# A change to a kernel

A Trainium2 kernel in raw Bass. Each change is traced through the code before it is run; then its result is given, and at the end why.

## The kernel

This version passes the check below. Parts that the changes do not touch are left out, as marked.

~~~python
import math
from contextlib import ExitStack
import numpy as np
import concourse.bass as bass
from concourse import mybir
F32 = mybir.dt.float32
BF16 = mybir.dt.bfloat16
F16 = mybir.dt.float16
I32 = mybir.dt.int32
ALU = mybir.AluOpType
ACT = mybir.ActivationFunctionType
AX = mybir.AxisListType.X
P = 128
# ... lines 14 to 17 left out
class Sizes:
    def __init__(self, x, dst, Wk, Wa, w_time):
        self.N, self.IN = x.shape
        self.E = dst.shape[0]
        self.T, _, self.PROJ = Wk.shape
# ... lines 23 to 35 left out
        self.CE = self.E // P
# ... lines 37 to 39 left out
        self.CT = -(-(self.CE + (self.REST > 0)) // (2 * self.SG)) * 2 * self.SG
        used = (self.E + self.NO * (2 * P - 1)) // (2 * P) * 2
        self.G = 8
        self.NT = -(-used // (2 * self.G)) * 2 * self.G
# ... lines 44 to 52 left out
        self.REC = 8
        self.ONE, self.OWN, self.LO, self.SRC, self.SLOT = 3, 4, 5, 6, 7
        self.SC = self.VW
        self.SLOTC = self.SC + self.H + 1
# ... lines 57 to 63 stand in the diff
    n = [0]
    def link(ins):
        n[0] += 1
        ins.then_inc(sem, 1)
        eng.wait_ge(sem, base + n[0])
    return link, n
def bc(ap, axis, count):
    shape = list(ap.shape)
    shape.insert(axis, count)
    return ap.unsqueeze(axis).broadcast_to(shape)
class Scope:
    held = []
    def __init__(self, nc, ctx, tag):
        self.nc, self.ctx, self.tag = nc, ctx, tag
    def sb(self, name, shape, dt=F32):
        return self.ctx.enter_context(self.nc.sbuf_tensor(f"{self.tag}_{name}", shape, dt))
    def pb(self, name, shape=(P, 512), dt=F32):
        return self.ctx.enter_context(self.nc.psum_tensor(f"{self.tag}_{name}", list(shape), dt))
    def far(self, name, shape, dt=F32):
        return self.ctx.enter_context(self.nc.sbuf_tensor(f"{self.tag}_{name}", shape, dt, side="right"))
    def sem(self, name):
        self.held.append(self.nc.alloc_semaphore(f"{self.tag}_{name}"))
        return self.held[-1]
    @classmethod
    def retire(cls, nc):
        nc.clear_and_free_semaphores(cls.held)
        cls.held = []
        nc.all_engine_barrier()
def constants(nc, k, S):
    with ExitStack() as ctx:
        s = Scope(nc, ctx, "const")
        ramp_i = s.sb("ramp_i", [P, P], I32)
        s_pool = s.sem("pool")
        s_dve = s.sem("dve")
        block = ctx.enter_context(nc.Block())
        @block.gpsimd
        def _(pool):
            link, _ = chain(pool, s_pool)
            link(nc.gpsimd.memset(k.ident[:], 0.0))
            link(nc.gpsimd.affine_select(out=k.ident[:], in_=k.ident[:], compare_op=ALU.not_equal, fill=1.0,
                                         base=0, pattern=[[-1, P]], channel_multiplier=1))
            link(nc.gpsimd.iota(ramp_i[:], pattern=[[1, P]], base=0, channel_multiplier=0))
            link(nc.gpsimd.memset(k.ones[:], 1.0))
            link(nc.gpsimd.affine_select(out=k.below[:], in_=k.ones[:], compare_op=ALU.is_gt, fill=0.0,
                                         base=0, pattern=[[1, P]], channel_multiplier=-1))
        @block.vector
        def _(dve):
            link, _ = chain(dve, s_dve)
            dve.wait_ge(s_pool, 3)
            link(nc.vector.tensor_copy(k.ident_b[:], k.ident[:]))
            link(nc.vector.tensor_copy(k.ramp[:], ramp_i[:]))
            link(nc.vector.tensor_copy(k.ramp16[:], bc(k.ramp[:], 2, 16)))
# ... lines 116 to 125 left out
def group_nodes(nc, k, S, ntype, slots, w, *params):
    T, NO, CN, NTT, N = S.T, S.NO, S.CN, S.NTT, S.N
    RN = N - CN * P
    per = 512 // NO
    parts = [(t, min(t + per, T)) for t in range(0, T, per)]
    with ExitStack() as ctx:
# ... lines 132 to 135 left out
        one = s.sb("one", [P, T, NO])
# ... lines 137 to 144 left out
        inval = s.sb("inval", [P, NO])
# ... lines 146 to 149 left out
        s_ids, s_ty, s_none, s_in, s_n, s_dve, s_one, s_sum, s_addr, s_scat, s_out = [
            s.sem(n) for n in ("ids", "ty", "none", "in", "n", "dve", "one", "sum", "addr", "scat", "out")]
        block = ctx.enter_context(nc.Block())
        NIN = 16 * ((CN > 0) + (RN > 0))
        @block.sync
        def _(sp):
            sp.wait_ge(s_ty, 1)
            if CN:
                sp.dma_start(ty[:, 0:CN], ntype[0:CN * P].rearrange("(p c) -> p c", p=P)).then_inc(s_in, 16)
            if RN:
                sp.dma_start(ty[0:RN, CN:CN + 1], ntype[CN * P:N].unsqueeze(1)).then_inc(s_in, 16)
            sp.wait_ge(s_none, 1)
            sp.dma_start(slots.rearrange("(p c) o -> p (c o)", p=P), none[:]).then_inc(s_n, 16)
            sp.wait_ge(s_scat, 16 * NO)
            sp.dma_start(k.nodes[:], slots.rearrange("(p c) o -> p (c o)", p=P)).then_inc(s_out, 16)
            sp.wait_ge(s_out, 16)
        @block.scalar
        def _(act):
            projection_weights(nc, k, S, w, *params)
        @block.gpsimd
        def _(pool):
            last_slot = nc.gpsimd.to_reg(P * NTT - 1)
            if CN:
                nc.gpsimd.iota(ids[:, 0:CN], pattern=[[1, CN]], base=0, channel_multiplier=CN).then_inc(s_ids, 1)
            if RN:
                nc.gpsimd.iota(ids[:, CN:NO], pattern=[[0, 1]], base=CN * P, channel_multiplier=1).then_inc(s_ids, 1)
            pool.wait_ge(s_n, 16)
            pool.wait_ge(s_addr, 1)
            pool.wait_ge(s_ids, (CN > 0) + (RN > 0))
            for c in range(NO):
                nc.gpsimd.indirect_dma_start(slots, bass.IndirectOffsetOnAxis(addr[:, c:c + 1], 0), ids[:, c:c + 1], None,
                                             bounds_check=last_slot, oob_is_err=False).then_inc(s_scat, 16)
            pool.wait_ge(s_scat, 16 * NO)
        @block.tensor
        def _(pe):
            pe.wait_ge(s_one, 1)
            for n, (a, b) in enumerate(parts):
                w = (b - a) * NO
                x = one[:, a:b, :].rearrange("p t c -> p (t c)")
                nc.tensor.matmul(pB[n][:, 0:w], k.below[:], x, start=True, stop=True)
                last = nc.tensor.matmul(pC[n][:, 0:w], k.ones[:], x, start=True, stop=True)
            last.then_inc(s_sum, 1)
# ... lines 192 to 233 left out
    _, types = nc.values_load_multi_w_load_instructions(
        k.ttype[0:1, bass.ds(n * S.B, S.B)], engines=[eng.engine], min_val=0, max_val=S.T - 1,
        skip_runtime_bounds_check_because="a tile's type")
# ... lines 237 to 244 left out
def project(nc, k, S, x, w, table, joint):
    H, DK, PROJ, T, KC, B, NBT, N, IN = S.H, S.DK, S.PROJ, S.T, S.KC, S.B, S.NBT, S.N, S.IN
    TAIL = PROJ - (H - 1) * DK
    WN, QO = S.TW, S.KW
    RB = 4
    RK = 3
    with ExitStack() as ctx:
# ... lines 252 to 258 left out
        s_wq, s_clr, s_xT, s_xTc, s_p, s_kv, s_turn, s_dve, s_x = [
            s.sem(n) for n in ("wq", "clr", "xT", "xTc", "p", "kv", "turn", "dve", "x")]
        s_g = [s.sem(f"g{h}") for h in range(RB)]
        s_sc = [s.sem(f"sc{h}") for h in range(RK)]
        block = ctx.enter_context(nc.Block())
        @block.sync
        def _(sp):
            sp.dma_start(joint[:, S.OUT:], x).then_inc(s_x, 16)
            for h in range(RK):
                sp.wait_ge(s_sc[h], 16 * B * ((NBT + RK - 1 - h) // RK))
            sp.wait_ge(s_x, 16)
        @block.gpsimd
        def _(pool):
            last_node = nc.gpsimd.to_reg(N - 1)
            def gathers(n):
# ... lines 274 to 276 left out
                for j in range(B):
                    nc.gpsimd.indirect_dma_start(xr[n % RB][:, j, :], None, x,
                                                 bass.IndirectOffsetOnAxis(k.nodes[:, n * B + j:n * B + j + 1], 0),
                                                 bounds_check=last_node, oob_is_err=False).then_inc(s_g[n % RB], 16)
# ... lines 281 to 286 left out
            for n in range(NBT):
                if n + RB - 1 < NBT:
                    gathers(n + RB - 1)
                for j in range(B):
                    pool.wait_ge(s_kv, n * B + j + 1)
                    pool.sem_inc(s_turn, 1)
                    nc.gpsimd.indirect_dma_start(table, bass.IndirectOffsetOnAxis(k.nodes[:, n * B + j:n * B + j + 1], 0), kv[n % RK][:, j, :], None,
                                                 bounds_check=last_node, oob_is_err=False).then_inc(s_sc[n % RK], 16)
# ... lines 295 to 323 left out
        def _(act):
            for n in range(NBT):
                for j in range(2):
                    act.wait_ge(s_xT, 2 * n + j + 1)
                    if n >= 2:
                        act.wait_ge(s_p, (n - 1) * B)
                    nc.scalar.activation(xT[n % 2][:, 2 * j:2 * j + 2, :], pT[n % 2][j][:], ACT.Copy).then_inc(s_xTc, 1)
# ... lines 331 to 359 left out
def sort_edges(nc, k, S, src, dst, edge_attr, recs, otile1, bys, far, e, table, w_time, b_time):
    CT, SG, NO = S.CT, S.SG, S.NO
    with ExitStack() as ctx:
        s = Scope(nc, ctx, "sort")
        tails = s.sb("tails", [1, S.NO], I32)
        own = s.sb("own", [P, 2, CT])
        piece = s.sb("piece", [P, 2, 2, CT], BF16)
        inval = s.sb("inval", [P, CT])
# ... lines 368 to 379 left out
def count_owners(nc, k, S, src, dst, edge_attr, recs, otile1, tails, own, piece, inval, ln, ramp_hi, oh_lo, oh_hi, tri, sel, block4, base):
    CT, CE, REST, SG, NO, NT = S.CT, S.CE, S.REST, S.SG, S.NO, S.NT
    NG = CT // SG
    LN = S.LN
    TC = -(-NT // 4)
    assert TC <= 512
    with ExitStack() as ctx:
# ... lines 387 to 402 left out
        s_in, s_ea, s_dve, s_c, s_oh, s_h, s_hc, s_o, s_oc, s_ot, s_rec, s_pad, s_prep = [
            s.sem(n) for n in ("in", "ea", "dve", "c", "oh", "h", "hc", "o", "oc", "ot", "rec", "pad", "prep")]
        block = ctx.enter_context(nc.Block())
        @block.sync
        def _(sp):
            sp.wait_ge(s_c, 1)
            for d, a in enumerate((dst, src)):
                sp.dma_start(raw[:, d, 0:CE], a[0:CE * P].rearrange("(p c) -> p c", p=P)).then_inc(s_in, 16)
                if REST:
                    sp.dma_start(raw[0:REST, d, CE:CE + 1], a[CE * P:].unsqueeze(1)).then_inc(s_in, 16)
            sp.wait_ge(s_c, 2)
            sp.dma_start(ea[:, 0:CE, :], edge_attr[0:CE * P, :].rearrange("(p c) f -> p c f", p=P)).then_inc(s_ea, 16)
# ... lines 415 to 421 stand in the diff
            sp.wait_ge(s_hc, 3)
            sp.dma_start(otile1, otile[1][:]).then_inc(s_pad, 16)
            sp.wait_ge(s_pad, 144)
        @block.scalar
        def _(act):
            act.wait_ge(s_ea, 32 if REST else 16)
            nc.scalar.activation(ln[:], ea[:, :, 0:3], ACT.Ln, bias=1.0)
        @block.gpsimd
        def _(pool):
            link, _ = chain(pool, s_prep)
            link(nc.gpsimd.iota(ramp_ti[:], pattern=[[1, NT]], base=0, channel_multiplier=0))
            link(nc.gpsimd.affine_select(out=tri[:], in_=k.ones[:], compare_op=ALU.is_gt, fill=0.0,
                                         base=0, pattern=[[-1, P]], channel_multiplier=1))
            link(nc.gpsimd.memset(sel[:], 0.0))
            for q in range(8):
                for off in (0, 16):
                    for t in range(4):
                        link(nc.gpsimd.affine_select(out=sel[:, q, :], in_=sel[:, q, :], compare_op=ALU.not_equal, fill=1.0,
                                                     base=-(q // 4 * 32 + off + q % 4 * 4 + t), pattern=[[0, P]], channel_multiplier=1))
            link(nc.gpsimd.memset(block4[:], 0.0))
            for r in range(0, 64, 4):
                link(nc.gpsimd.affine_select(out=block4[:], in_=block4[:], compare_op=ALU.not_equal, fill=1.0,
                                             base=-r, pattern=[[-1, 4], [0, P]], channel_multiplier=1))
        @block.vector
        def _(dve):
            link, _ = chain(dve, s_dve)
            nc.vector.memset(raw[:, :, CE:CT], 100 * P).then_inc(s_c, 1)
            nc.vector.memset(ea[:, CE:CT, :], 0.0).then_inc(s_c, 1)
# ... lines 450 to 455 left out
            link(nc.vector.tensor_scalar(st[:, 0, :], k.ramp[:, 0:NO], float(P), None, ALU.mult))
            link(nc.vector.tensor_copy(ramp_hi[:], bc(st[:, 0, :], 2, SG)))
            dve.wait_ge(s_in, 64 if REST else 32)
            link(nc.vector.tensor_copy(own[:], raw[:]))
# ... lines 460 to 466 stand in the diff
                    one_hots(nc, S, k, oh_lo, oh_hi, piece, ramp_hi, par, (2 * i + par) * SG).then_inc(s_oh, 1)
            dve.wait_ge(s_h, NG + 1)
# ... lines 469 to 472 left out
            for d in range(2):
                dve.wait_ge(s_o, d + 1)
                link(nc.vector.tensor_copy(st[:, 4, :], pO[1][:, 0:NO]))
                link(nc.vector.tensor_scalar(sti[:], st[:, 4, :], float(2 * P - 1), None, ALU.add))
# ... lines 477 to 487 left out
                nc.vector.tensor_scalar(ge[:], ramp_ti[:], stc[0:NO, d:d + 1], None, ALU.is_ge).then_inc(s_oc, 1)
# ... lines 489 to 517 left out
def place_edges(nc, k, S, recs, bys, e, table, w_time, b_time, tails, own, piece, inval, ln, ramp_hi, oh_lo, oh_hi, tri, sel, block4, base):
    CT, SG, NO, NT, REC, LN = S.CT, S.SG, S.NO, S.NT, S.REC, S.LN
# ... lines 520 to 522 left out
    with ExitStack() as ctx:
# ... lines 524 to 526 left out
        rec = s.sb("rec", [P, 2, SG, REC])
        rows = s.sb("rows", [64, 2, 4, P], BF16)
        t_lo = s.sb("t_lo", [P, 2, LN, P], F16)
        whole = s.sb("whole", [P, 2, LO])
# ... lines 531 to 544 left out
        s_stage, s_oh, s_rowp, s_rows, s_tps, s_tlo, s_l, s_selr, s_addr, s_link, s_turn, s_rec, s_whole = [
            s.sem(n) for n in ("stage", "oh", "rowp", "rows", "tps", "tlo", "l", "selr", "addr", "link", "turn", "rec", "whole")]
        s_b, s_eq, s_cnt, s_cur, s_low = [[s.sem(f"{n}{d}") for d in range(2)] for n in ("b", "eq", "cnt", "cur", "low")]
        s_scat = [s.sem(f"scat{p}") for p in range(2)]
# ... lines 549 to 553 left out
        block = ctx.enter_context(nc.Block())
# ... lines 555 to 672 left out
        def _(dve):
# ... lines 674 to 697 left out
            def body(g, par, i, more):
                link, n_link = chain(dve, s_link, g * PER)
                for u in range(U):
# ... lines 701 to 715 left out
                    nc.vector.tensor_tensor(prod[:, u % 2], pL[u % 2][:, 0:LO].rearrange("p (t o) -> p t o", t=LN),
                                            oh_hi[:, par, d, :, half * LN:(half + 1) * LN].rearrange("p o t -> p t o"),
                                            ALU.mult).then_inc(s_selr, 1)
# ... lines 719 to 723 left out
                link(nc.vector.scalar_tensor_tensor(out=slot_i[:], in0=found[:, par], scalar=4.0, in1=below[:, par], op0=ALU.mult, op1=ALU.add))
                nc.vector.tensor_scalar(slot_l[:], slot_i[:], P - 1, None, ALU.bitwise_and)
                link(nc.vector.tensor_scalar(slot_i[:], slot_i[:], 7, None, ALU.logical_shift_right))
                link(nc.vector.scalar_tensor_tensor(out=slot[:], in0=slot_l[:], scalar=float(NT), in1=slot_i[:], op0=ALU.mult, op1=ALU.add))
                dve.wait_ge(s_scat[par], i * (16 * SG))
                link(nc.vector.tensor_tensor(addr[:, par], slot[:], bc(inval[:, bass.ds(g * SG, SG)], 1, 2), ALU.add))
                nc.vector.tensor_copy(rec[:, par, :, S.SLOT].bitcast(I32), addr[:, par, 1, :]).then_inc(s_addr, 1)
                assert n_link[0] == PER, n_link
# ... lines 732 to 746 stand in the diff
def ring(j, size):
    return j % size
def turn_of(i, j, size, period):
    return (period // size) * i + j // size
def exchange(nc, k, S, e, table, recs, spill, mid, runs, bys):
    NT, G, DK, PROJ, TD, H, NO, N, RC, REC = S.NT, S.G, S.DK, S.PROJ, S.TD, S.H, S.NO, S.N, S.RC, S.REC
# ... lines 753 to 758 left out
    HG = G // 2
# ... lines 760 to 762 left out
    R = 3
    PER = 12
    TAIL = NS - NS // PER * PER
    NOW = S.NOW
    assert TAIL >= 4
    with ExitStack() as ctx:
# ... lines 769 to 772 left out
        pb = [s.sb(f"pb{n}", [P, G, RC]) for n in range(R)]
        rec = [s.sb(f"rec{n}", [P, G, REC]) for n in range(4)]
        at = [s.sb(f"at{n}", [P, G, H + 1]) for n in range(2)]
        of = [s.sb(f"of{n}", [P, G], I32) for n in range(R)]
# ... lines 777 to 786 left out
        (s_oh, s_ot, s_otc, s_gat, s_ev, s_own, s_att, s_dve, s_sco, s_turn, s_lob, s_of, s_lt, s_ltc, s_sin, s_sinv, s_q) = [
            s.sem(n) for n in ("oh", "ot", "otc", "gat", "ev", "own", "att", "dve", "sco", "turn", "lob", "of",
                               "lt", "ltc", "sin", "sinv", "q")]
        s_u, s_tu, s_fr, s_as = [[s.sem(f"{n}{h}") for h in range(2)] for n in ("u", "tu", "fr", "as")]
# ... lines 791 to 797 stand in the diff
                    step(PER * i + j, i, j, 4)
            for j in range(TAIL):
                step(NS - TAIL + j, NS // PER, j, TAIL - 1 - j)
        @block.sync
        def _(sp):
            def records(n, j):
                q = ring(j, 4)
                sp.dma_start(rec[q][:], recs_v[:, bass.ds(n * G, G), :]).then_inc(s_rec[q], 16)
            for n in range(4):
                records(n, n)
            def step(n, i, j, left):
# ... lines 809 to 815 left out
                sp.dma_start(runs[:, bass.ds(n * G, G), :], at[h][:]).then_inc(s_as[h], 16)
                sp.wait_ge(s_sco, n + 1)
                sp.dma_start(mid[:, bass.ds(n * G + NOW, S.LATER), :], pb[q][:, NOW:G, :]).then_inc(s_mid[q], 16)
# ... lines 819 to 821 left out
            for q in range(R):
                sp.wait_ge(s_v[q], 16 * (-(-(NS - q) // R)))
# ... lines 824 to 830 stand in the diff
                pool.wait_ge(s_of, n + 1)
                pool.wait_ge(s_v[q], 16 * turn_of(i, j, R, PER))
# ... lines 833 to 840 stand in the diff
                for t in range(NOW):
                    forward(nc, S, pb[q], t, bys, last_slot).then_inc(s_fwd[q], 16)
# ... lines 843 to 850 left out
            for q in range(R):
                pool.wait_ge(s_fwd[q], 16 * NOW * (-(-(NS - q) // R)))
        @block.scalar
        def _(act):
            def lows(n, i, j):
# ... lines 856 to 858 left out
                nc.scalar.activation(lob[ring(j, 2)][:], rec[q][:, :, S.LO], ACT.Copy).then_inc(s_lob, 1)
            def sources(n, i, j):
                q = ring(j, R)
                act.wait_ge(s_row[q], 16 * G * turn_of(i, j, R, PER))
                nc.scalar.activation(of[q][:], rec[ring(j, 4)][:, :, S.SRC], ACT.Copy).then_inc(s_of, 1)
            def owners(n, i, j):
                h, q, r = ring(j, 2), ring(j, 4), ring(j, R)
                act.wait_ge(s_mid[r], 16 * turn_of(i, j, R, PER))
                act.wait_ge(s_fwd[r], 16 * NOW * turn_of(i, j, R, PER))
# ... lines 868 to 870 left out
                nc.scalar.activation(at[h][:, :, H:H + 1], rec[q][:, :, S.OWN:S.OWN + 1], ACT.Copy).then_inc(s_own, 1)
# ... lines 872 to 932 left out
        def _(pe):
# ... lines 934 to 949 left out
            def gathers(n, j):
                _, tiles = nc.values_load_multi_w_load_instructions(
# ... lines 952 to 974 left out
        def _(dve):
# ... lines 976 to 982 left out
            def parts_of_turns(n):
                dve.wait_ge(s_sinv, n)
                for u in range(2):
                    dve.wait_ge(s_tu[u], n + 1)
                    part = frac[:, u * HG:(u + 1) * HG, :]
                    nc.vector.scalar_tensor_tensor(out=part, in0=part, scalar=MAGIC, in1=pU[u],
                                                   op0=ALU.subtract, op1=ALU.subtract).then_inc(s_fr[u], 1)
            def step(n, i, j, left):
# ... lines 991 to 1008 left out
                link(nc.vector.tensor_tensor(rk, rk, bc(pQ[0][:], 2, H), ALU.mult))
                nc.vector.tensor_reduce(at[h][:, :, 0:H], rk, op=ALU.add, axis=AX).then_inc(s_att, 1)
                link(nc.vector.tensor_tensor(ck, ck, bc(pQ[1][:], 2, H), ALU.mult))
# ... lines 1012 to 1015 left out
            parts_of_turns(0)
            rounds(dve, step)
# ... lines 1018 to 1023 stand in the diff
    SCALE = 1.0 / math.sqrt(S.DK)
    with ExitStack() as ctx:
        s = Scope(nc, ctx, f"soft{d}")
# ... lines 1027 to 1030 left out
        run = s.sb("run", [SPn, C + 1])
# ... lines 1032 to 1034 left out
        keep = s.sb("keep", [H, 2, P])
        carry = s.sb("carry", [H, P + 2])
        cin = s.sb("cin", [SPn, H])
        zero = s.sb("zero", [P, P])
        pE = s.pb("pE")
# ... lines 1040 to 1049 stand in the diff
        @block.sync
        def _(sp):
            kv = keys.rearrange("t e -> (t e)")
            sp.wait_ge(s_k, 1)
            sp.dma_start(key[:, 1:C + 1], kv[0:SPn * C].rearrange("(p c) -> p c", p=SPn)).then_inc(s_in, 16)
            if SPn > 1:
                with nc.allow_non_contiguous_dma(reason="one word of each partition"):
                    sp.dma_start(key[1:SPn, 0:1], kv[0:SPn * C].rearrange("(p c) -> p c", p=SPn)[0:SPn - 1, C - 1:C]).then_inc(s_in, 16)
                    sp.dma_start(key[0:SPn - 1, C + 1:C + 2], kv[0:SPn * C].rearrange("(p c) -> p c", p=SPn)[1:SPn, 0:1]).then_inc(s_in, 16)
            for h in range(H):
                sp.dma_start(a[:, h, :].rearrange("p (t e) -> p t e", e=P),
                             att_d[0:SPn * TP, h, :].rearrange("(p t) e -> p t e", p=SPn)).then_inc(s_a, 16)
# ... lines 1062 to 1073 left out
        def _(pe):
            for f in range(2):
                pe.wait_ge(s_c, f + 1)
                nc.tensor.transpose(pE[0:H, f * P:f * P + SPn], ends[:, f, :], k.ident[0:SPn, 0:SPn]).then_inc(s_t, 1)
            for n in range(2):
                pe.wait_ge(s_c, 3 + n)
                nc.tensor.transpose(pE[0:H, 0:SPn], ends[:, 2, :], k.ident[0:SPn, 0:SPn]).then_inc(s_t, 1)
                pe.wait_ge(s_e, n + 1)
                src = carry[:, 0:SPn] if n % 2 == 0 else carry[:, 2:SPn + 2]
# ... lines 1083 to 1104 stand in the diff
        @block.vector
        def _(dve):
# ... lines 1107 to 1112 left out
            link(nc.vector.tensor_scalar(low[:], run[:, 0:C], -LOW, LOW, ALU.mult, ALU.add))
# ... lines 1114 to 1120 left out
            def scans(n, back, data0, src, dst, form, first, op0, op1):
# ... lines 1122 to 1130 left out
                nc.vector.tensor_tensor_scan(at(carry[:, 1:SPn + 1]), at(keep[:, form, 0:SPn]), at(pE[0:H, 0:SPn]), first, op0, op1).then_inc(s_e, 1)
# ... lines 1132 to 1136 left out
            def last_of_run(n):
                for h in range(H):
                    last = nc.vector.tensor_tensor(m[:, h, :], m[:, h, :], stop[:], ALU.mult)
                link(last)
                scans(n, True, run[:, 1:C + 1], m, v, 1, 0.0, ALU.mult, ALU.add)
            scans(0, False, low[:], a, m, 0, LOW, ALU.add, ALU.max)
# ... lines 1143 to 1149 stand in the diff
    key = s.sb("key", [P, NB * 32])
    lo_i = s.sb("lo_i", [P, NT], I32)
    keyT = s.sb("keyT", [P, NK, P])
    attT = s.sb("attT", [P, NB, P])
# ... lines 1154 to 1159 stand in the diff
    def width(n):
        return min(P, NB * 32 - n * P)
    @block.sync
    def _(sp):
        if load is not None:
            sp.dma_start(crd[:], load).then_inc(s_r, 16)
        for n, bs in enumerate(keyed):
            sp.wait_ge(s_kc, n + 1)
            for b in bs:
                sp.dma_start(keys[b * P:b * P + width(b), :], keyT[0:width(b), b, :]).then_inc(s_o, 16)
        v = att_d.rearrange("(b t) h e -> (t h) b e", t=32)
        for n, bs in enumerate(loads):
            sp.wait_ge(s_c, n + 1)
            sp.dma_start(v[:, bs[0]:bs[0] + len(bs), :], attT[:, bs[0]:bs[0] + len(bs), :]).then_inc(s_o, 16)
        sp.wait_ge(s_o, 16 * (NK + len(loads)))
    @block.vector
    def _(dve):
        if load is not None:
            dve.wait_ge(s_r, 16)
        if NB * 32 > NT:
            nc.vector.memset(key[:, NT:NB * 32], -1.0)
            nc.vector.memset(att[:, NT:NB * 32, :], 0.0)
        nc.vector.tensor_copy(key[:, 0:NT], crd[:, :, H]).then_inc(s_key, 1)
        nc.vector.tensor_copy(att[:, 0:NT, :], crd[:, :, 0:H]).then_inc(s_sp, 1)
        link, _ = chain(dve, s_dve)
        link(nc.vector.tensor_copy(lo_i[:], crd[:, :, H]))
        link(nc.vector.tensor_scalar(lo_i[:], lo_i[:], P - 1, None, ALU.bitwise_and))
        link(nc.vector.tensor_scalar(k.lo[:], crd[:, :, H], 0.0, PAD_LO, ALU.is_lt, ALU.mult))
        nc.vector.tensor_tensor(k.lo[:], k.lo[:], lo_i[:], ALU.add)
    @block.tensor
    def _(pe):
        pe.wait_ge(s_key, 1)
        for n, bs in enumerate(keyed):
            if n >= 2:
                pe.wait_ge(s_kc, n - 1)
            for j, b in enumerate(bs):
                last = nc.tensor.transpose(pK[n % 2][0:width(b), j, :], key[:, b * P:b * P + width(b)], k.ident[:])
            last.then_inc(s_kt, 1)
        pe.wait_ge(s_sp, 1)
        for n, bs in enumerate(loads):
            if n >= 2:
                pe.wait_ge(s_c, n - 1)
# ... lines 1202 to 1209 stand in the diff
                last = nc.scalar.activation(keyT[0:width(b), b, :], pK[n % 2][0:width(b), j, :], ACT.Copy)
            last.then_inc(s_kc, 1)
# ... lines 1212 to 1224 stand in the diff
        def _(sp):
            sp.dma_start(alT[:], alpha_d.rearrange("(b t) h e -> (t h) b e", t=32)).then_inc(s_i, 16)
            if tiles is not None:
                sp.dma_start(tiles[:], of).then_inc(s_o, 16)
                sp.wait_ge(s_o, 16)
        @block.tensor
        def _(pe):
            pe.wait_ge(s_i, 16)
            for n, bs in enumerate(loads):
                if n >= 2:
                    pe.wait_ge(s_c, n - 1)
# ... lines 1236 to 1243 stand in the diff
                                     pA[n % 2][:, 0:len(bs), :].rearrange("p b e -> p (b e)"), ACT.Copy).then_inc(s_c, 1)
def aggregate(nc, k, S, s2, d, rows_v, head, al, total, crd=None, mid=None, bys=None):
    NT, G, DK, H, VW, NO = S.NT, S.G, S.DK, S.H, S.VW, S.NO
    NS = NT // G
    AW = VW + H
    HG = G // 2
    row = [s2.sb(f"row{n}", [P, G, AW]) for n in range(4)]
    WT = G if bys is not None else G - 2
    oh = [s2.sb(f"oh{n}", [P, G, P]) for n in range(2)]
# ... lines 1253 to 1257 left out
    s_v = [s2.sem(f"v{n}") for n in range(4)]
    s_w, s_p, s_add, s_oh, s_neg, s_off, s_den, s_al, s_x = [s2.sem(n) for n in ("w", "p", "add", "oh", "neg", "off", "den", "al", "x")]
    s_wp = s2.sem("wp")
    block = s2.ctx.enter_context(nc.Block())
    SKIP = S.AHEAD if bys is not None else 0
    if bys is not None:
        pb = [s2.sb(f"pb{n}", [P, S.LATER, S.RC]) for n in range(4)]
        s_pb, s_sc = [[s2.sem(f"{n}{j}") for j in range(4)] for n in ("pb", "sc")]
        s_turn = s2.sem("turn")
        s_f = s2.sem("f")
# ... lines 1268 to 1274 left out
    def load(eng, n, j):
        eng.dma_start(row[j][:, :, 0:VW], rows_v[:, bass.ds(n * G, G), 0:VW]).then_inc(s_v[j], 16)
    @block.gpsimd
    def _(pool):
        if bys is not None:
            last_slot = nc.gpsimd.to_reg(P * S.NT - 1)
            with pool.Fori(0, (NS - SKIP) // 4) as i:
                for j in range(4):
                    pool.wait_ge(s_pb[j], 16 * (i + 1))
                    pool.sem_inc(s_turn, 1)
                    for t in range(S.LATER):
                        forward(nc, S, pb[j], t, bys, last_slot).then_inc(s_sc[j], 16)
        else:
            def step(n, j, i, left):
                pool.wait_ge(s_v[j], 16 * (i + 1))
                r = row[j][:, WT:G, head:head + H * DK].rearrange("p t (h f) -> p t h f", h=H)
                nc.gpsimd.tensor_tensor(r, r, bc(al[:, bass.ds(n * G + WT, G - WT), :], 3, DK), ALU.mult).then_inc(s_wp, 1)
            rounds(pool, step)
# ... lines 1293 to 1314 left out
    def _(pe):
        def step(n, j, i, left):
            h = j % 2
            pe.wait_ge(s_oh, n + 1)
            pe.wait_ge(s_w, n + 1)
            pe.wait_ge(s_al, n + 1)
            if bys is None:
                pe.wait_ge(s_wp, n + 1)
            for t in range(G):
                if t % 2 == 0:
                    pe.wait_ge(s_add, n * HG + t // 2 + 1)
                last = nc.tensor.matmul(pS[j % SETS * HG + t // 2][:, 0:AW], oh[h][:, t, :], row[j][:, t, :],
                                        start=(t % 2 == 0), stop=(t % 2 == 1))
                if t % 2:
                    last.then_inc(s_p, 1)
        rounds(pe, step)
# ... lines 1331 to 1349 left out
    def _(dve):
# ... lines 1351 to 1361 left out
        def add(n, j):
            _, tiles = nc.values_load_multi_w_load_instructions(
# ... lines 1364 to 1377 left out
        link, _ = chain(dve, s_den)
# ... lines 1379 to 1381 left out
        for h in range(H):
            part = sums[:, :, head + h * DK:head + (h + 1) * DK]
# ... lines 1384 to 1390 left out
def store_sums(nc, k, S, total, joint, W, Wa, ba, b3, ones3):
    OUT, NO, N, OC = S.OUT, S.NO, S.N, S.OC
# ... lines 1393 to 1398 left out
        part = s.sb("part", [3, S.T * S.IN], BF16)
        less = s.sb("less", [3, 2])
        s_o, s_w, s_wr, s_b, s_part = s.sem("o"), s.sem("w"), s.sem("wr"), s.sem("b"), s.sem("part")
        block = ctx.enter_context(nc.Block())
        @block.sync
        def _(sp):
            sp.dma_start(raw[:], bc(ba.rearrange("t n -> (t n)"), 0, 3)).then_inc(s_b, 16)
            if NO > 1:
                sp.dma_start(joint[0:(NO - 1) * P, 0:OUT].rearrange("(o p) f -> p o f", p=P),
                             t[:, 0:NO - 1, 0:OUT]).then_inc(s_o, 16)
            sp.dma_start(joint[(NO - 1) * P:N, 0:OUT], t[0:S.LAST, NO - 1, 0:OUT]).then_inc(s_o, 16)
            sp.wait_ge(s_o, 32 if NO > 1 else 16)
        @block.scalar
        def _(act):
            for c in range(OC):
                nc.scalar.dma_start(W[:, c], Wa[:, c * P:(c + 1) * P, :].rearrange("t p n -> p t n")).then_inc(s_w, 16)
                nc.scalar.dma_start(W2[:, c], Wa[:, OUT + c * P:OUT + (c + 1) * P, :].rearrange("t p n -> p t n")).then_inc(s_w, 16)
        @block.vector
        def _(dve):
            link, _ = chain(dve, s_part)
            nc.vector.memset(ones3[:], 1.0)
            nc.vector.tensor_scalar(less[:, 0:1], k.ident[0:3, 0:1], -1.0, None, ALU.add)
            link(nc.vector.tensor_scalar(less[:, 1:2], k.ident[0:3, 2:3], -1.0, None, ALU.mult))
            dve.wait_ge(s_b, 16)
            for n in range(2):
                link(nc.vector.tensor_copy(part[:], raw[:]))
                link(nc.vector.scalar_tensor_tensor(out=raw[:], in0=part[:], scalar=less[:, n:n + 1], in1=raw[:],
                                                    op0=ALU.mult, op1=ALU.add))
            nc.vector.tensor_copy(b3[:], raw[:])
            dve.wait_ge(s_w, 32 * OC)
            nc.vector.tensor_tensor(W, W, W2[:], ALU.add).then_inc(s_wr, 1)
            dve.wait_ge(s_wr, 1)
def output(nc, k, S, W, joint, b3, ones3, gamma, beta, out):
    T, OUT, IN, B, NBT, N, OC = S.T, S.OUT, S.IN, S.B, S.NBT, S.N, S.OC
    RB = 4
    with ExitStack() as ctx:
        s = Scope(nc, ctx, "out")
        par = s.sb("par", [P, T, 2 * IN])
# ... lines 1437 to 1451 left out
        s_par, s_clr, s_aT, s_aTc, s_p, s_y, s_z, s_link, s_m1, s_m2, s_q1, s_q2, s_var, s_root, s_turn = [
            s.sem(n) for n in ("par", "clr", "aT", "aTc", "p", "y", "z", "link", "m1", "m2", "q1", "q2", "var", "root", "turn")]
        s_g = [s.sem(f"g{n}") for n in range(RB)]
        s_sc = [s.sem(f"sc{h}") for h in range(2)]
        block = ctx.enter_context(nc.Block())
        @block.sync
        def _(sp):
            for j, of in enumerate((gamma, beta)):
                sp.dma_start(par[:, :, j * IN:(j + 1) * IN], bc(of, 0, P)).then_inc(s_par, 16)
            for h in range(2):
                sp.wait_ge(s_sc[h], 16 * B * ((NBT + 1 - h) // 2))
        @block.gpsimd
        def _(pool):
            last_node = nc.gpsimd.to_reg(N - 1)
            def gathers(n):
# ... lines 1467 to 1469 left out
                for j in range(B):
                    nc.gpsimd.indirect_dma_start(row[n % RB][:, j, :], None, joint,
                                                 bass.IndirectOffsetOnAxis(k.nodes[:, n * B + j:n * B + j + 1], 0),
                                                 bounds_check=last_node, oob_is_err=False).then_inc(s_g[n % RB], 16)
# ... lines 1474 to 1479 left out
            for n in range(NBT):
# ... lines 1481 to 1484 left out
                for j in range(B):
                    nc.gpsimd.indirect_dma_start(out, bass.IndirectOffsetOnAxis(k.nodes[:, n * B + j:n * B + j + 1], 0), z[n % 2][:, j, :], None,
                                                 bounds_check=last_node, oob_is_err=False).then_inc(s_sc[n % 2], 16)
# ... lines 1488 to 1543 left out
        def _(dve):
# ... lines 1545 to 1548 left out
            for m in range(NBT + 1):
# ... lines 1550 to 1552 left out
                if m < NBT:
# ... lines 1554 to 1561 left out
                    nc.vector.tensor_scalar(mean[:, 0, :], total[:, 0, :], -1.0 / IN, None, ALU.mult).then_inc(s_m1, 1)
# ... lines 1563 to 1574 left out
                nc.vector.tensor_scalar(var[:], dev[:], 1.0 / IN, LN_EPS, ALU.mult, ALU.add).then_inc(s_var, 1)
                dve.wait_ge(s_root, m + 1)
                link(nc.vector.reciprocal(inv[:], root[:]))
                if n >= 0:
                    if n >= 2:
                        dve.wait_ge(s_sc[n % 2], 16 * B * (n // 2))
# ... lines 1581 to 1584 left out
                if m < NBT:
                    for j in range(B):
                        last = nc.vector.scalar_tensor_tensor(out=v[:, j, :], in0=u[:, j, :], scalar=inv[:, 0, j:j + 1], in1=x[:, j, :],
                                                              op0=ALU.mult, op1=ALU.add, accum_out=total[:, 1, j:j + 1])
                    link(last)
class Kept:
    pass
def gnn_resnorm(nc, x, src, dst, edge_attr_5, node_type_19, Wk, bk, Wq, bq, Wv, bv, Wa, ba, gamma, beta, w_time, b_time, out):
    Scope.held = []
    S = Sizes(x, dst, Wk, Wa, w_time)
# ... lines 1595 to 1601 stand in the diff
    runs = nc.dram_tensor("runs", [P, S.NT, S.H + 1], F32, kind="Internal").ap()
    otile1 = nc.dram_tensor("otile1", [1, S.NT], I32, kind="Internal").ap()
    keys = [nc.dram_tensor(f"keys{d}", [S.NT2, P], F32, kind="Internal").ap() for d in range(2)]
    att = [nc.dram_tensor(f"att{d}", [S.NT2, S.H, P], F32, kind="Internal").ap() for d in range(2)]
    alpha = [nc.dram_tensor(f"alpha{d}", [S.NT2, S.H, P], F32, kind="Internal").ap() for d in range(2)]
    with ExitStack() as ctx:
        s = Scope(nc, ctx, "kept")
# ... lines 1609 to 1611 left out
        k.ramp = s.sb("ramp", [P, P])
# ... lines 1613 to 1618 left out
        with ExitStack() as ctx1:
# ... lines 1620 to 1625 left out
            w.s_w = s1.sem("w")
# ... lines 1627 to 1629 left out
        with ExitStack() as ctx2:
            s2 = Scope(nc, ctx2, "edge")
            k.otile = [s2.sb("otile0", [1, S.NT], I32)]
            with ExitStack() as ctx3:
                e = Kept()
                sort_edges(nc, k, S, src, dst, edge_attr_5, recs, otile1, bys, Scope(nc, ctx3, "far"), e, table, w_time, b_time)
                Scope.retire(nc)
                exchange(nc, k, S, e, table, recs, spill, mid, runs, bys)
            Scope.retire(nc)
            AW = S.VW + S.H
            k.lo = s2.sb("lo", [P, S.NT], BF16)
            k.head0 = S.TD
# ... lines 1642 to 1648 stand in the diff
            with ExitStack() as ctx3:
# ... lines 1650 to 1656 stand in the diff
                with ExitStack() as ctx4:
                    to_runs(nc, k, S, Scope(nc, ctx4, "runs1"), 1, crd, keys[1], att[1])
            softmax(nc, k, S, 1, att[1], keys[1], alpha[1])
            Scope.retire(nc)
            with ExitStack() as ctx3:
                acc1 = Scope(nc, ctx3, "acc1").sb("acc1", [P, S.NO * AW])
                with ExitStack() as ctx4:
                    al = Scope(nc, ctx4, "agg1").sb("al", [P, S.NT2, S.H])
                    k.otile.append(Scope(nc, ctx4, "agg1").sb("otile1", [1, S.NT], I32))
# ... lines 1666 to 1692 left out
~~~

## The check

Each version is built for the chip and then run in the instruction-level simulator with its race detector on. The run must end, and the outputs must be finite and agree with the reference within bounds. A version can fail by a data race, a semaphore race, a deadlock, NaN or inf, wrong values, a read of memory that it has not written, or a refusal by the build. The simulator fills memory that was never written with NaN and refuses most reads of bytes that still belong to an earlier tile. The race detector takes semaphore waits and drains, with what follows from them, as order. Queue order serves between TensorE's matmuls and transposes, except in the row-tile case below; on another engine it does not order a compute instruction's write after an earlier compute instruction's read, whatever the distance. It also counts as data races, when nothing orders them, two engines on one PSUM bank and 32-partition quadrant, reads included; two matmuls from different row tiles of one tiling mode into one bank and quadrant; and two Pool instructions in which different Q7 cores both read or both write the same 16 partitions, the cores being counted from each operand's start partition. A wait on an engine's compute instruction covers its earlier compute instructions. Most reads of SBUF or PSUM bytes last written under another tensor's name are refused, padding included.

## Change 1, to the kernel above

~~~diff
--- before.py
+++ after.py
@@ -57,7 +57,8 @@
         self.RCW = self.SLOTC + 1
         self.NOW = 3
         self.LATER = self.G - self.NOW
-        self.AHEAD = 16
+        self.BESIDE = (4, 16, 4)
+        self.AHEAD = sum(self.BESIDE)
         self.RC = -(-self.RCW // 8) * 8
         assert self.NT % 32 == 0
 def chain(eng, sem, base=0):
@@ -415,7 +416,7 @@
             if REST:
                 sp.dma_start(ea[0:REST, CE, :], edge_attr[CE * P:, :]).then_inc(s_ea, 16)
             sp.wait_ge(s_rec, 1)
-            r = recs.rearrange("(p c) f -> p c f", p=P)
+            r = recs[0:P * NT, :].rearrange("(p c) f -> p c f", p=P)
             for n in range(8):
                 w = NT // 8
                 sp.dma_start(r[:, n * w:(n + 1) * w, :], padrec[:]).then_inc(s_pad, 16)
@@ -460,7 +461,8 @@
             link(nc.vector.tensor_scalar(raw[:], raw[:], P - 1, None, ALU.bitwise_and))
             link(nc.vector.tensor_copy(piece[:, :, 0, :], raw[:]))
             link(nc.vector.tensor_tensor(piece[:, :, 1, :], own[:], raw[:], ALU.subtract))
-            link(nc.vector.tensor_scalar(inval[:], own[:, 0, :], 100.0 * P, float(1 << 20), ALU.is_ge, ALU.mult))
+            link(nc.vector.tensor_scalar(inval[:], own[:, 0, :], 100.0 * P, float(P * NT), ALU.is_ge, ALU.mult))
+            nc.vector.tensor_tensor(inval[:, CE:CT], inval[:, CE:CT], k.ramp[:, 0:CT - CE], ALU.add)
             with dve.Fori(0, NG // 2) as i:
                 for par in range(2):
                     dve.wait_ge(s_h, 2 * i + par)
@@ -732,15 +734,13 @@
             in_turns(dve, NG, body)
         @block.gpsimd
         def _(pool):
-            last_slot = nc.gpsimd.to_reg(P * NT - 1)
             def body(g, par, i, more):
                 pool.wait_ge(s_rec, g + 1)
                 pool.wait_ge(s_addr, g + 2)
                 pool.sem_inc(s_turn, 1)
                 for t in range(SG):
                     nc.gpsimd.indirect_dma_start(recs, bass.IndirectOffsetOnAxis(addr[:, par, 0, t:t + 1], 0),
-                                                 rec[:, par, t, :], None, bounds_check=last_slot,
-                                                 oob_is_err=False).then_inc(s_scat[par], 16)
+                                                 rec[:, par, t, :], None).then_inc(s_scat[par], 16)
             in_turns(pool, NG, body)
             for par in range(2):
                 pool.wait_ge(s_scat[par], (NG // 2) * 16 * SG)
@@ -791,7 +791,7 @@
         s_row, s_v, s_mid, s_fwd = [[s.sem(f"{n}{h}") for h in range(R)] for n in ("row", "v", "mid", "fwd")]
         s_rec = [s.sem(f"rec{h}") for h in range(4)]
         block = ctx.enter_context(nc.Block())
-        recs_v = recs.rearrange("(p c) f -> p c f", p=P)
+        recs_v = recs[0:P * NT, :].rearrange("(p c) f -> p c f", p=P)
         def rounds(eng, step):
             with eng.Fori(0, NS // PER) as i:
                 for j in range(PER):
@@ -824,7 +824,6 @@
                 sp.wait_ge(s_mid[q], 16 * (-(-(NS - q) // R)))
         @block.gpsimd
         def _(pool):
-            last_node = nc.gpsimd.to_reg(N - 1)
             last_slot = nc.gpsimd.to_reg(P * S.NT - 1)
             def gathers(n, i, j):
                 q = ring(j, R)
@@ -833,8 +832,7 @@
                 pool.sem_inc(s_turn, 1)
                 for t in range(G):
                     nc.gpsimd.indirect_dma_start(row[q][:, t, TD:TD + S.TW], None, table,
-                                                 bass.IndirectOffsetOnAxis(of[q][:, t:t + 1], 0),
-                                                 bounds_check=last_node, oob_is_err=False).then_inc(s_row[q], 16)
+                                                 bass.IndirectOffsetOnAxis(of[q][:, t:t + 1], 0)).then_inc(s_row[q], 16)
             def scatters(n, q):
                 pool.wait_ge(s_sco, n + 1)
                 pool.sem_inc(s_turn, 1)
@@ -1018,6 +1016,30 @@
 def forward(nc, S, pb, t, bys, last_slot):
     return nc.gpsimd.indirect_dma_start(bys, bass.IndirectOffsetOnAxis(pb[:, t, S.SLOTC:S.SLOTC + 1].bitcast(I32), 0), pb[:, t, :], None,
                                         bounds_check=last_slot, oob_is_err=False)
+class Early:
+    def __init__(self, nc, s, S, mid, bys, part, size):
+        self.nc, self.S, self.mid, self.bys, self.size = nc, S, mid, bys, size
+        self.first, self.count = sum(S.BESIDE[0:part]), S.BESIDE[part]
+        self.pb = [s.sb(f"pb{n}", [P, S.LATER, S.RC]) for n in range(size)]
+        self.s_pb, self.s_sc = [[s.sem(f"{n}{j}") for j in range(size)] for n in ("pb", "sc")]
+        self.s_turn = s.sem("turn")
+    def loads(self, act):
+        S, size = self.S, self.size
+        for n in range(self.count):
+            if n >= size:
+                act.wait_ge(self.s_sc[n % size], 16 * S.LATER * (n // size))
+            m = self.first + n
+            self.nc.scalar.dma_start(self.pb[n % size][:], self.mid[:, m * S.G + S.NOW:(m + 1) * S.G, :]).then_inc(self.s_pb[n % size], 16)
+    def forwards(self, pool):
+        S, size = self.S, self.size
+        last_slot = self.nc.gpsimd.to_reg(P * S.NT - 1)
+        for n in range(self.count):
+            pool.wait_ge(self.s_pb[n % size], 16 * (n // size + 1))
+            pool.sem_inc(self.s_turn, 1)
+            for t in range(S.LATER):
+                forward(self.nc, S, self.pb[n % size], t, self.bys, last_slot).then_inc(self.s_sc[n % size], 16)
+        for n in range(size):
+            pool.wait_ge(self.s_sc[n], 16 * S.LATER * (self.count // size))
 def softmax(nc, k, S, d, att_d, keys, alpha_d, mid=None, bys=None):
     TP, SPn, H, NT2 = S.TP, S.SP, S.H, S.NT2
     C = TP * P
@@ -1040,10 +1062,7 @@
         pF = s.pb("pF")
         s_in, s_a, s_dve, s_sub, s_exp, s_c, s_t, s_e, s_f, s_k, s_x = [
             s.sem(n) for n in ("in", "a", "dve", "sub", "exp", "c", "t", "e", "f", "k", "x")]
-        if bys is not None:
-            s_turn = s.sem("turn")
-            pb = [s.sb(f"pb{n}", [P, S.LATER, S.RC]) for n in range(8)]
-            s_pb, s_sc = [[s.sem(f"{n}{j}") for j in range(8)] for n in ("pb", "sc")]
+        early = Early(nc, s, S, mid, bys, 1, 8) if bys is not None else None
         block = ctx.enter_context(nc.Block())
         w = NT2 - SPn * TP
         NIN = 1 + 2 * (SPn > 1)
@@ -1083,22 +1102,12 @@
                 nc.tensor.transpose(pF[0:SPn, 0:H], src, k.ident[0:H, 0:H]).then_inc(s_f, 1)
         @block.gpsimd
         def _(pool):
-            if bys is not None:
-                last_slot = nc.gpsimd.to_reg(P * S.NT - 1)
-                for n in range(S.AHEAD):
-                    pool.wait_ge(s_pb[n % 8], 16 * (n // 8 + 1))
-                    pool.sem_inc(s_turn, 1)
-                    for t in range(S.LATER):
-                        forward(nc, S, pb[n % 8], t, bys, last_slot).then_inc(s_sc[n % 8], 16)
-                for n in range(8):
-                    pool.wait_ge(s_sc[n], 16 * S.LATER * (S.AHEAD // 8))
+            if early is not None:
+                early.forwards(pool)
         @block.scalar
         def _(act):
-            if bys is not None:
-                for n in range(S.AHEAD):
-                    if n >= 8:
-                        act.wait_ge(s_sc[n % 8], 16 * S.LATER * (n // 8))
-                    nc.scalar.dma_start(pb[n % 8][:], mid[:, n * S.G + S.NOW:(n + 1) * S.G, :]).then_inc(s_pb[n % 8], 16)
+            if early is not None:
+                early.loads(act)
             for h in range(H):
                 act.wait_ge(s_sub, h + 1)
                 nc.scalar.activation(a[:, h, :], a[:, h, :], ACT.Exp, scale=SCALE).then_inc(s_exp, 1)
@@ -1143,7 +1152,7 @@
             last_of_run(1)
             for h in range(H):
                 nc.vector.tensor_tensor(a[:, h, :], a[:, h, :], v[:, h, :], ALU.subtract).then_inc(s_sub, 1)
-def to_runs(nc, k, S, s, d, crd, keys, att_d, load=None):
+def to_runs(nc, k, S, s, d, crd, keys, att_d, load=None, mid=None, bys=None):
     NT, H, NB = S.NT, S.H, S.NB
     NK = -(-NB * 32 // P)
     att = s.sb("att", [P, NB * 32, H])
@@ -1154,6 +1163,7 @@
     pA = [s.pb(f"pA{n}", [P, 4, P]) for n in range(2)]
     pK = [s.pb(f"pK{n}", [P, 4, P]) for n in range(2)]
     s_r, s_dve, s_sp, s_key, s_t, s_c, s_kt, s_kc, s_o = [s.sem(n) for n in ("r", "dve", "sp", "key", "t", "c", "kt", "kc", "o")]
+    early = Early(nc, s, S, mid, bys, 0, 4) if bys is not None else None
     block = s.ctx.enter_context(nc.Block())
     loads = [list(range(b, min(b + 4, NB))) for b in range(0, NB, 4)]
     keyed = [list(range(b, min(b + 4, NK))) for b in range(0, NK, 4)]
@@ -1202,8 +1212,14 @@
             for j, b in enumerate(bs):
                 last = nc.tensor.transpose(pA[n % 2][:, j, :], att[:, b * 32:(b + 1) * 32, :].rearrange("p t h -> p (t h)"), k.ident[:])
             last.then_inc(s_t, 1)
+    @block.gpsimd
+    def _(pool):
+        if early is not None:
+            early.forwards(pool)
     @block.scalar
     def _(act):
+        if early is not None:
+            early.loads(act)
         for n, bs in enumerate(keyed):
             act.wait_ge(s_kt, n + 1)
             for j, b in enumerate(bs):
@@ -1212,13 +1228,14 @@
         for n, bs in enumerate(loads):
             act.wait_ge(s_t, n + 1)
             nc.scalar.activation(attT[:, bs[0]:bs[0] + len(bs), :], pA[n % 2][:, 0:len(bs), :], ACT.Copy).then_inc(s_c, 1)
-def weights(nc, k, S, d, alpha_d, al, tiles=None, of=None):
+def weights(nc, k, S, d, alpha_d, al, tiles=None, of=None, mid=None, bys=None):
     NB, H = S.NB, S.H
     with ExitStack() as ctx2:
         s2 = Scope(nc, ctx2, f"al{d}")
         alT = s2.sb("alT", [P, NB, P])
         s_i, s_t, s_c, s_o = s2.sem("i"), s2.sem("t"), s2.sem("c"), s2.sem("o")
         pA = [s2.pb(f"pA{n}", [P, 4, P]) for n in range(2)]
+        early = Early(nc, s2, S, mid, bys, 2, 4) if bys is not None else None
         block = ctx2.enter_context(nc.Block())
         loads = [list(range(b, min(b + 4, NB))) for b in range(0, NB, 4)]
         @block.sync
@@ -1236,8 +1253,14 @@
                 for j, b in enumerate(bs):
                     last = nc.tensor.transpose(pA[n % 2][:, j, :], alT[:, b, :], k.ident[:])
                 last.then_inc(s_t, 1)
+        @block.gpsimd
+        def _(pool):
+            if early is not None:
+                early.forwards(pool)
         @block.scalar
         def _(act):
+            if early is not None:
+                early.loads(act)
             for n, bs in enumerate(loads):
                 act.wait_ge(s_t, n + 1)
                 nc.scalar.activation(al[:, bs[0] * 32:(bs[-1] + 1) * 32, :].rearrange("p t h -> p (t h)"),
@@ -1595,7 +1618,7 @@
     slots = nc.dram_tensor("slots", [P * S.NTT, 1], I32, kind="Internal").ap()
     joint = nc.dram_tensor("joint", [S.N, S.OUT + S.IN], F32, kind="Internal").ap()
     table = nc.dram_tensor("table", [S.N, S.TW], F32, kind="Internal").ap()
-    recs = nc.dram_tensor("recs", [P * S.NT, S.REC], F32, kind="Internal").ap()
+    recs = nc.dram_tensor("recs", [2 * P * S.NT, S.REC], F32, kind="Internal").ap()
     spill = nc.dram_tensor("spill", [P, S.NT, S.VW], F32, kind="Internal").ap()
     mid = nc.dram_tensor("mid", [P, S.NT, S.RC], F32, kind="Internal").ap()
     bys = nc.dram_tensor("bys", [P * S.NT, S.RC], F32, kind="Internal").ap()
@@ -1642,7 +1665,7 @@
             bys_v = bys.rearrange("(p c) f -> p c f", p=P)
             with ExitStack() as ctx3:
                 crd = Scope(nc, ctx3, "runs0").sb("crd", [P, S.NT, S.H + 1])
-                to_runs(nc, k, S, Scope(nc, ctx3, "runs0"), 0, crd, keys[0], att[0], runs)
+                to_runs(nc, k, S, Scope(nc, ctx3, "runs0"), 0, crd, keys[0], att[0], runs, mid, bys)
             softmax(nc, k, S, 0, att[0], keys[0], alpha[0], mid, bys)
             Scope.retire(nc)
             k.acc0 = s2.sb("acc0", [P, S.NO * AW])
@@ -1650,7 +1673,7 @@
                 crd = Scope(nc, ctx3, "runs1").sb("crd", [P, S.NT, S.H + 1])
                 with ExitStack() as ctx4:
                     al = Scope(nc, ctx4, "agg0").sb("al", [P, S.NT2, S.H])
-                    weights(nc, k, S, 0, alpha[0], al)
+                    weights(nc, k, S, 0, alpha[0], al, mid=mid, bys=bys)
                     with ExitStack() as ctx5:
                         aggregate(nc, k, S, Scope(nc, ctx5, "sum0"), 0, spill, k.head0, al, k.acc0, crd, mid, bys)
                 Scope.retire(nc)
~~~

### Trace

1. The hunks, in order.
   - `Sizes`: `AHEAD` becomes `sum(BESIDE)` = 4 + 16 + 4 = 24; it was 16.
   - `count_owners`, sync: the pad view covers `recs[0:P * NT]` only.
   - `count_owners`, vector: `inval` is `P * NT` instead of `1 << 20`, and a new unlinked add of `k.ramp` goes into columns CE:CT.
   - `place_edges`, Pool: the scatter into `recs` loses its bounds check.
   - `exchange`: `recs_v` takes the lower half, and the gathers from `table` lose their bounds check.
   - New class `Early`: `pb` buffers, `s_pb`, `s_sc`, `s_turn`, loads on ACT, forwards on Pool.
   - `softmax`: inline code is replaced by `Early` part 1, size 8.
   - `to_runs`: `Early` part 0, size 4, and a new Pool block.
   - `weights`: `Early` part 2, size 4, and a new Pool block.
   - DRAM `recs` doubles in rows; the two calls pass `mid` and `bys`.

2. `AHEAD`. Part 0 has `first` 0 and handles turns 0 to 3, part 1 has `first` 4 and handles 4 to 19, and part 2 has `first` 20 and handles 20 to 23. Together they are 0 to 23, and `aggregate` starts after `SKIP = S.AHEAD` = 24. Its Pool loop runs `(NS - SKIP) // 4` trips. NT is a multiple of 32, so NS is a multiple of 4, and so is NS − 24; no turn is dropped. Whether NS exceeds 24 depends on E, which is not printed, and the matching loads in `aggregate` are left out. Both are written in terms of `SKIP` as far as the printed lines show.

3. `Early` semaphores, size 4, count 4. Loads n = 0..3 have no wait, each adding 16 to its own `s_pb[n]`. Forwards wait 16 × (0 + 1) = 16 on each, then issue `LATER` = 5 scatters with 16 each on `s_sc[n]`, giving 80. The final wait is 16 × 5 × (4 // 4) = 80 and is met. Size 8, count 16: load 8 waits `s_sc[0]` ≥ 80, which the five scatters of turn 0 reach; forward 8 waits `s_pb[0]` ≥ 32; load 15 waits `s_sc[7]` ≥ 80; the end wait is 16 × 5 × 2 = 160. A buffer is reloaded only after all its readers reached the full count, which the Trainium skill's DMA page requires. Each buffer has one load in flight on its semaphore, so no partial fills mix.

4. Can ACT block Pool or the reverse? In `to_runs` and `weights` ACT issues four DMAs without waiting and goes on to its copies. In `softmax` ACT waits on `s_sc`, which Pool raises from `s_pb` alone. The order equals the removed inline code's, and every removed increment and wait has its twin in the class. No cycle forms.

5. Who writes `mid` before turn 0 is read in `to_runs`? `exchange` stores columns NOW:G with `s_mid`, and its sync engine ends with `sp.wait_ge(s_mid[q], 16 * (-(-(NS - q) // R)))`. A `Scope.retire` with an all-engine barrier follows before `to_runs`. Columns m·8+3 to m·8+8 match what was stored.

6. Lifetime of the new `pb`. `runs0_pb*` lives in ctx3 until `to_runs` returns; Pool's end wait covers all reads and, through `s_pb`, all writes. `weights` holds its buffers in its own ctx2, likewise drained. Names `runs0_pb0`, `soft0_pb0`, `al0_pb0` and `sum0_pb0` differ. Space: `weights` coexists with `crd`, `al` and `acc0`, and the later `aggregate` holds those plus four `pb` of the same shape plus four `row` and two `oh`. `to_runs` grows by 4 × 5 × RC × 4 bytes per partition; the total cannot be formed because NT and RC are not printed. Semaphores grow by nine in each of two intervals between retires.

7. Does `to_runs` for d = 1 suffer? `bys` defaults to None there, so `early` is None and both uses are guarded. The empty Pool block does nothing.

8. The new `inval` add. Input `inval` is written by the linked `tensor_scalar` just before, so that read is ordered. `k.ramp` comes from `constants`; width CT − CE is at most one round-up and nonempty, since `memset(raw[:, :, CE:CT]...)` takes the same slice. All operands are fp32 in SBUF starting at partition 0. The add itself is not linked; is a later reader unordered? The next printed linked op, `tensor_copy(st[:, 4, :], ...)`, waits for a later Vector instruction, and a wait covers earlier ones. `place_edges` reads `inval` only after that.

9. Real edges in column CE when REST > 0. `ramp[:, 0]` is 0, so their address stays exact. Columns past CE contain pads only.

10. Where do pads go without the bounds check? Their address is slot + P·NT + j, with j the column past CE. `slot = slot_l * NT + slot_i` with `slot_l` at most 127. If the pad's rank is its count within its own column, ranks run 0 to 127, `slot_i` is 0, and slot is p·NT for p below 128; the address is P·NT + p·NT + j, below 2·P·NT while j < NT. If the rank is 0 throughout, the address is P·NT + j. Either lies in the upper half. The lines forming `found` and `below` are left out; pads have high part 12800, beyond every `ramp_hi` value while NO is at most 100, so `prod` multiplies by zeros and `found` gets no base.

11. Could two in-flight scatters hit one row of the upper half? Different columns have different j, so different rows for a rank pattern as in step 10. Nobody reads the rows of the upper half: pads and `exchange` view `recs[0:P * NT]`. The fp32 sums stay far below 2^24.

12. Pad records as `d = 1` destinations. `addr[:, par, 1]` goes into SLOT of records in the junk half, never loaded. `forward` keeps `bounds_check=last_slot`, so empty-slot records behave as before.

13. Unchecked gathers from `table`. An index is SRC of a record in the lower half, either a real source below N or the value in `padrec`, whose lines are left out. `project` and `output` carry an `s_clr` for rows that a skipped gather leaves unwritten, while the semaphore list of `exchange` has no such clear. That suggests pad sources were already in range.

14. Weighing. Semaphore counts, lifetimes and the partition of turns 0..23 all close. The riskiest new access is the unchecked scatter into the upper half of `recs`; `recs` doubled to `[2 * P * S.NT, S.REC]` together with `slot_l` masked by `P - 1` closes it, short of the unseen rank lines. Second is the unchecked gather through `padrec`. Remaining doubt is SBUF space in `to_runs`. The forecast is that this version should pass.

Verdict before the run: it passes the check (chance of passing: 80 in 100).

### Result

The version passed the check. It also gave the right result on a Trainium2 chip.

## Why change 1 passed

A near version failed with a data race:

~~~text
RaceCondition: Single-core race (core 0)
WRITE(recs) without proper synchronization with prior op WRITE(recs) that updates place_scat1 to 12464, but this WRITE only waited on place_scat1 >= 12288. Both are SDMA packets (numbered per (queue, engine) ring, over the whole run, in the order their producers registered them): prior is packet #1755 on SWDGE queue 0 (qPoolDynamic) engine 8; current is packet #1756 on SWDGE queue 0 (qPoolDynamic) engine 0: different SDMA engines of one queue, and nothing but a waited semaphore orders packets across engines. Remedy: wait the earlier DMA's semaphore before issuing the later one, or keep every p [cut]
[cut]
~~~

From that version to this one:

~~~diff
--- before.py
+++ after.py
@@ -463,4 +463,5 @@
             link(nc.vector.tensor_tensor(piece[:, :, 1, :], own[:], raw[:], ALU.subtract))
             link(nc.vector.tensor_scalar(inval[:], own[:, 0, :], 100.0 * P, float(P * NT), ALU.is_ge, ALU.mult))
+            nc.vector.tensor_tensor(inval[:, CE:CT], inval[:, CE:CT], k.ramp[:, 0:CT - CE], ALU.add)
             with dve.Fori(0, NG // 2) as i:
                 for par in range(2):
~~~

The riskiest edit takes `bounds_check=last_slot` off the scatters into `recs`. Pads used to be marked `float(1 << 20)`, above `P * NT - 1`, so they were dropped. Now they are marked `float(P * NT)` and written to the upper half of the doubled `recs`, while `recs[0:P * NT, :]` keeps every printed later reader in the lower half.

One Pool turn waits on `s_rec` and `s_addr` and then issues `SG` scatters with no wait between them; the one wait on `s_scat[par]` printed for a turn is in the Vector body, ahead of the `s_addr` increment. Their rows must therefore be disjoint. The added line puts `k.ramp[:, 0:CT - CE]` on columns `CE:CT`, so pad column CE + j lands j rows further on. If the unprinted rank lines give the same slots in each pad column, as is likely, no row repeats across columns.

The near version lacks only that line, and its run shows two writes of `recs`. The prior raises `place_scat1` to 12464, and the later one waited only for 12288. The gap is 176 = 11 × 16, so the prior is the eleventh scatter after that threshold, and the later write is likely another pad column of the same turn. The message states the deciding rule, and the Trainium skill's DMA page agrees: only a waited completion semaphore orders packets across engines.

The trace in hindsight. Step 11 decided it: "Different columns have different j, so different rows". The near run confirms that this offset is what keeps scatters in flight apart. Step 14 credits the doubled `recs` and the `P - 1` mask with closing the scatter; these keep it in bounds, while the race is closed by the `k.ramp` add.

Steps 10 and 11 rest on unprinted lines for `found` and `below`, step 13 on unprinted `padrec` lines and a guess from the missing `s_clr`, and step 2 on unprinted loads in `aggregate`. The pass settles for these inputs that space suffices, that the unchecked gathers read valid rows, and that the turn split gives right values. The chip run gave the right result too. The near version on a chip: not run.

To carry over. When a scatter loses the bounds check that dropped its padding entries, check that the padding writes of all scatters in flight between two semaphore waits go to disjoint rows, as well as to rows in bounds that nobody reads.
